# A change to a kernel

A Trainium2 kernel in raw Bass for eight cores. Each change is traced through the code before it is run; then its result is given, and at the end why.

## The inputs

From the reference program:

~~~python
kernel_name = 'mk_seq_postln_d1_jaxref_4096_dffe32'
def setup_inputs(seed: int = 0):
    np.random.seed(seed)
    _w = jnp.asarray
    def _L0_attn_setup():
        import jax, jax.numpy as jnp
        import numpy as np
        EMB_DIM = 4096
        N_HEADS = 32
        QKV_DIM = EMB_DIM // N_HEADS
        B, S = (4, 4096)
        key = jax.random.key(seed)
        ks = jax.random.split(key, 7)
        std = 1.0 / np.sqrt(EMB_DIM)
        x = jax.random.normal(ks[0], (B, S, EMB_DIM), dtype=jnp.float32)
        Wq = jax.random.normal(ks[1], (EMB_DIM, QKV_DIM, N_HEADS), dtype=jnp.float32) * std
        bq = jnp.zeros((QKV_DIM, N_HEADS), dtype=jnp.float32)
        Wk = jax.random.normal(ks[2], (EMB_DIM, QKV_DIM, 1), dtype=jnp.float32) * std
        bk = jnp.zeros((QKV_DIM, 1), dtype=jnp.float32)
        Wv = jax.random.normal(ks[3], (EMB_DIM, QKV_DIM, 1), dtype=jnp.float32) * std
        bv = jnp.zeros((QKV_DIM, 1), dtype=jnp.float32)
        return {'x': x, 'Wq': Wq, 'bq': bq, 'Wk': Wk, 'bk': bk, 'Wv': Wv, 'bv': bv}
    _L0_attn_in = _L0_attn_setup()
    def _L0_ffn_setup():
        import jax, jax.numpy as jnp
        import numpy as np
        SCALING = 32.0 / 16.0
        key = jax.random.key(seed)
        ks = jax.random.split(key, 7)
        B, T, D, O, R, E = (4, 2048, 4096, 4096, 16, 8)
        x = jax.random.normal(ks[0], (B, T, D), dtype=jnp.float32)
        base_W = jax.random.normal(ks[1], (O, D), dtype=jnp.float32) * D ** (-0.5)
        base_b = jax.random.normal(ks[2], (O,), dtype=jnp.float32) * 0.01
        router_W = jax.random.normal(ks[3], (2 * E - 1, D), dtype=jnp.float32) * D ** (-0.5)
        router_b = jax.random.normal(ks[4], (2 * E - 1,), dtype=jnp.float32) * 0.01
        A = jax.random.normal(ks[5], (E, R, D), dtype=jnp.float32) * D ** (-0.5)
        Bm = jax.random.normal(ks[6], (E, O, R), dtype=jnp.float32) * R ** (-0.5)
        assigned_idx = 0
        others = [i for i in range(E) if i != assigned_idx]
        expert_map = jnp.array([assigned_idx] * E + others, dtype=jnp.int32)
        return {'x': x, 'base_W': base_W, 'base_b': base_b, 'router_W': router_W, 'router_b': router_b, 'A': A, 'B': Bm, 'expert_map': expert_map}
    _L0_ffn_in = _L0_ffn_setup()
    _d = {
        "L0_attn_x": _L0_attn_in["x"],
        "L0_attn_Wq": _L0_attn_in["Wq"],
        "L0_attn_bq": _L0_attn_in["bq"],
        "L0_attn_Wk": _L0_attn_in["Wk"],
        "L0_attn_bk": _L0_attn_in["bk"],
        "L0_attn_Wv": _L0_attn_in["Wv"],
        "L0_attn_bv": _L0_attn_in["bv"],
        "L0_ffn_base_W": _L0_ffn_in["base_W"],
        "L0_ffn_base_b": _L0_ffn_in["base_b"],
        "L0_ffn_router_W": _L0_ffn_in["router_W"],
        "L0_ffn_router_b": _L0_ffn_in["router_b"],
        "L0_ffn_A": _L0_ffn_in["A"],
        "L0_ffn_B": _L0_ffn_in["B"],
        "L0_ffn_expert_map": _L0_ffn_in["expert_map"],
    }
    _x0 = _d["L0_attn_x"]
    _d["L0_attn_x"] = jax.random.normal(jax.random.fold_in(jax.random.key(seed), 1), (2, 8192, 4096), dtype=_x0.dtype)
    del _x0
    return _d
~~~

## The kernel

This version passes the check below. Parts that the changes do not touch are left out, as marked.

~~~python
from contextlib import ExitStack
import numpy as np
import ml_dtypes
import concourse.bass as bass
import concourse.mybir as mybir
from concourse.bass_utils import run_bass_kernel_spmd
F32 = mybir.dt.float32
BF16 = mybir.dt.bfloat16
I32 = mybir.dt.int32
AF = mybir.ActivationFunctionType
ALU = mybir.AluOpType
AX = mybir.AxisListType
NT = 2048
T = 16
NCH = 32
# ... lines 16 to 23 left out
NSTEP = 8 * T
ZCOLS = 13 * HW
NJ = 6
# ... lines 27 to 32 left out
    def inc(self, instr, amount=1):
        instr.then_inc(self.h, amount)
        self.n += amount
        return self.n
# ... lines 37 to 76 left out
JOBS = [("z", h, t, False) for h, t in ahead_order()]
NA = len(JOBS)
JOBS += [("z", h, t, o) for h, t, o in BESIDE]
NB = len(JOBS)
# ... lines 81 to 89 left out
NJOB = len(JOBS)
# ... lines 91 to 95 left out
for _k, (_kind, _h, _t, _o) in enumerate(JOBS):
# ... lines 97 to 112 left out
for _h in range(NHS):
    TURN[_h] = sum(1 for g in range(_h) if SLOT[g] == SLOT[_h])
START = np.concatenate([[0], np.cumsum([gemm_mms(n) for n in range(NSTEP)])]).tolist()
def done_step(k):
    e = (k - NA + 1) * NCH
    return next(n for n in range(NSTEP) if START[n + 1] >= e)
# ... lines 119 to 121 left out
W_TILE = {h: (done_step(FINAL[h - 2]) + 2) // 8 + 1 for h in (9, 10, 11, 12)}
assert max(W_TILE.values()) < T, W_TILE
# ... lines 124 to 131 stand in the diff
        return nc.dram_tensor(name, shape, dt, kind=kind).ap()
    xt_d = dram("xt", [T, 128, D])
    wq_d = dram("wq", [NCH, 128, D])
    wk_d = dram("wk", [128, NCH, 128])
    wv_d = dram("wv", [128, NCH, 128])
# ... lines 137 to 139 left out
    wt_d = dram("wt", [NHS, 128, NCH, HW])
    bb_d = dram("bb", [D])
    ar_d = dram("ar", [128, NCH, 143])
# ... lines 143 to 153 left out
    dmask_h = nc.inline_tensor(bf(np.repeat(dm, 128, axis=1)), "c_dmask")
    low = (p % 32 < 16).astype(np.float32)
    m4 = (p[:, None] % 4 == np.arange(4)[None, :]).astype(np.float32)
    sel_h = nc.inline_tensor(
        np.ascontiguousarray(np.concatenate([low[:, None], 1.0 - low[:, None], m4], axis=1)), "c_sel")
# ... lines 159 to 161 left out
    with st:
# ... lines 163 to 167 left out
        def place(at, *what):
            for name, n, dt in what:
                sz = n * (2 if dt is BF16 else 4)
                mem[name] = nc.alloc_sbuf_tensor_at(name, [128, n], dt, offset=at)
                at += (sz + 31) // 32 * 32
            assert at <= top, (what[-1][0], at, top)
            return at
        at = place(base0, ("xT", T * D, BF16))
        wat = at
        at = place(at, ("w0", NCH * HW, BF16), ("w1", NCH * HW, BF16))
        at = place(at, ("wr", SUMMED * HW, BF16), ("std", T, F32), ("ep2", T, F32),
# ... lines 179 to 181 left out
        at = place(regQ, ("qk", T * 256, BF16))
        place(regQ, *[(f"wqs{i}", 2048, BF16) for i in range(4)])
        regT = at
        at = place(regT + 8192, ("wqk", NCH * 258, BF16), ("wv", NCH * 128, BF16),
                   ("biasqk", 256, F32))
        regV = at
        at = place(regV, ("vT", NT, BF16))
# ... lines 189 to 203 stand in the diff
              ("rst", T, F32), ("epsc", 1, F32), ("bvc", 1, F32), ("bqc", 1, F32),
              ("bqs", 32, F32))
        c1 = place(regT, ("btb", D, BF16), ("bb8", D, BF16))
        regC = c1
        c1 = place(regC, ("arw", NCH * 143, BF16))
        c1 = place(c1, ("ars0", 143, F32), ("ars1", 143, F32), ("ars2", 143, F32))
        assert c1 <= regV, (c1, regV)
        c2 = place(regV, ("rbb", 15, F32), ("iota", 120, BF16), ("emi", 15, I32), ("emf", 15, F32),
                   ("oh", 120, F32),
                   ("lg0", 15, F32), ("lg1", 15, F32), ("nmx0", 1, F32), ("nmx1", 1, F32),
                   ("er0", 15, F32), ("er1", 15, F32), ("sme0", 1, F32), ("sme1", 1, F32),
                   ("rcp", 1, F32), ("m8", 8, F32), ("rest", 15, F32), ("ps", 15, F32),
                   ("w8x", 120, F32), ("w8", 8, F32), ("hb0", 128, BF16), ("hb1", 128, BF16))
        assert c2 <= regV + 2 * NT, (c2, regV)
        place(regC, ("w2", NCH * HW, BF16))
        f1 = regC + NCH * HW * 2
        place(f1, ("tm0", 512, F32), ("tm1", 512, F32), *[(f"yo{i}", 512, F32) for i in range(3)])
        w2at = regC
        w12n = (w2at - (wat + NCH * HW * 2)) // 2 + NCH * HW
        w12h = nc.alloc_sbuf_tensor_at("w12", [128, w12n], BF16, offset=wat + NCH * HW * 2)
# ... lines 224 to 234 left out
        xT = m["xT"].rearrange("p (t c n) -> p t c n", t=T, c=NCH)
        W = [m[f"w{i}"].rearrange("p (c n) -> p c n", c=NCH) for i in range(3)]
        wqk = m["wqk"].rearrange("p (c n) -> p c n", c=NCH)
        wv = m["wv"].rearrange("p (c n) -> p c n", c=NCH)
        arw = m["arw"].rearrange("p (c n) -> p c n", c=NCH)
        qk = m["qk"].rearrange("p (t n) -> p t n", t=T)
        bn2 = m["bn2"].rearrange("p (t n) -> p t n", t=T)
        vT, WRt, idm, idf = m["vT"], m["wr"], m["idm"], m["idf"]
        QE = [m["qe0"], m["qe1"]]
        PB = [m["p0"], m["p1"]]
        KM = [[m["km00"], m["km01"]], [m["km10"], m["km11"]]]
        QM = [m["qm0"], m["qm1"]]
        low_, high_ = m["sel"][:, 0:1], m["sel"][:, 1:2]
# ... lines 248 to 259 left out
        s_id = mk("s_id"); s_bq = mk("s_bq"); s_bqr = mk("s_bqr"); s_scr = mk("s_scr")
# ... lines 261 to 272 left out
        s_q = mk("s_q"); s_qe = mk("s_qe"); s_vq = mk("s_vq"); s_ve = mk("s_ve")
        s_c2 = mk("s_c2"); s_pz = mk("s_pz")
        s_km = mk("s_km"); s_vm = mk("s_vm"); s_qx = mk("s_qx"); s_s = mk("s_s")
        s_ex = mk("s_ex"); s_nd = mk("s_nd"); s_xt = mk("s_xt"); s_tr = mk("s_tr")
# ... lines 277 to 279 left out
        s_ar = mk("s_ar"); s_bt = mk("s_bt"); s_c3 = mk("s_c3"); s_b8 = mk("s_b8")
# ... lines 281 to 289 left out
        def evicted(eng, k):
            if k in BY_ACT:
                eng.wait_ge(s_ge.h, BY_ACT[k] + 1)
            elif k in BY_DVE:
                eng.wait_ge(s_gd.h, BY_DVE[k] + 1)
# ... lines 295 to 303 stand in the diff
                def load_w(h):
                    s = SLOT[h]
# ... lines 306 to 330 left out
                for i in range(NQP):
# ... lines 332 to 335 left out
                        g.wait_ge(s_wqr.h, i - 3)
                    c, half = i // 2, i % 2
# ... lines 338 to 345 stand in the diff
                    s_pz.inc(g.memset(m[f"vm{i}"], 0.0))
                g.wait_ge(s_pz.h, 4)
                for i in range(2):
# ... lines 349 to 362 stand in the diff
                        g.wait_ge(s_nd.h, 4 * (H - 1))
                    dst = bass.AP(mem[f"vm{H % 2}"], 0, [[512, 128], [132, 4], [32, 4], [1, 4]])
# ... lines 365 to 371 stand in the diff
                    for h in W_TILE:
                        if W_TILE[h] == a:
                            load_w(h)
                    if a + 1 < T:
                        km(a + 1)
                        vm(2 * a + 2)
                        vm(2 * a + 3)
                g.wait_ge(s_nd.h, NSTEP)
# ... lines 380 to 383 left out
                s_b8.inc(g.dma_start(m["bb8"], bb_d.unsqueeze(0).to_broadcast([128, D])), 16)
# ... lines 385 to 389 left out
                for i in range(NJ * T):
                    t, j = i // NJ, i % NJ
# ... lines 392 to 397 left out
                    s_ca.inc(g.tensor_tensor(piece, m[f"tm{i % 2}"], piece, ALU.add))
            @blk.sync
            def _(sy):
                s_id.inc(sy.dma_start(idm, id_h.ap()), 16)
                s_id.inc(sy.dma_start(idf, idf_h.ap()), 16)
                s_id.inc(sy.dma_start(m["sel"], sel_h.ap()), 16)
                s_bq.inc(sy.dma_start(m["bqs"], bq_d), 16)
                s_bv.inc(sy.dma_start(m["bvc"], bv_d.unsqueeze(1)), 16)
                sy.wait_ge(s_bqr.h, 1)
                s_scr.inc(sy.dma_start(scr_b.unsqueeze(1), m["bqc"]), 16)
                sy.wait_ge(s_scr.h, 16)
                s_bqk.inc(sy.dma_start(m["biasqk"][:, 0:128],
                                       scr_b.unsqueeze(0).to_broadcast([128, 128])), 16)
                s_bqk.inc(sy.dma_start(m["biasqk"][:, 128:256],
                                       bk_d.unsqueeze(0).to_broadcast([128, 128])), 16)
                def store_z(k):
                    kind, h, t, o = JOBS[k]
                    evicted(sy, k)
                    ring, zo = (r_za, f"za{k % NZA}") if k < NA else (r_z, f"zo{(STORE[k] - NA) % 4}")
# ... lines 417 to 432 stand in the diff
                    r_za.landed(sy, i)
                for i in range(NSTORE - NA - 4, NSTORE - NA):
                    r_z.landed(sy, i)
                def load_row(t):
                    if t < 6:
                        sy.wait_ge(s_vv.h, t + 1)
                    elif t < 12:
                        sy.wait_ge(s_y.h, 8 * (t - 6) + 8)
                    else:
                        sy.wait_ge(s_vv.h, t - 5)
                    r = slice(t * 128, t * 128 + 128)
                    s_row[t % 6][0].inc(sy.dma_start(rows[t][:, 0:1536], z_d[r, 0:1536]), 16)
                    s_row[t % 6][1].inc(sy.dma_start(rows[t][:, 1536:ZCOLS], z_d[r, 1536:ZCOLS]), 16)
                def store_y(t):
                    for q in range(8):
                        dst = y_d[t * 128:t * 128 + 128, q * 512:q * 512 + 512]
                        if t < 12:
                            sy.wait_ge(s_y.h, 8 * t + q + 1)
                            r_y.issue(sy, dst, m[f"yo{(8 * t + q) % 3}"])
                        elif t < T - 1:
                            sy.wait_ge(s_y.h, 8 * t + q + 1)
                            r_y8.issue(sy, dst, y8[q])
                        else:
                            if q % 2 == 0:
                                sy.wait_ge(s_y.h, 8 * t + q // 2 + 1)
                            else:
                                sy.wait_ge(s_yv.h, q // 2 + 1)
                            r_y8.issue(sy, dst, y8[q])
                load_row(0)
                load_row(1)
# ... lines 463 to 470 stand in the diff
                    r_y8.landed(sy, i)
            @blk.tensor
            def _(te):
                def mm(k, c):
# ... lines 475 to 492 left out
                    if kind == "ar":
                        ins = te.matmul(out[:, 0:143], xT[:, t, c, :], arw[:, c, :],
                                        start=(c == 0), stop=(c == NCH - 1))
                        if c == NCH - 1:
                            s_g.inc(ins)
                        return
                    ins = te.matmul(out[:, 0:HW], xT[:, t, c, :], W[SLOT[h]][:, c, :],
                                    start=(c == 0), stop=(kind == "z" and c == NCH - 1))
                    if c < NCH - 1:
# ... lines 502 to 509 left out
                def values(gq):
# ... lines 511 to 513 left out
                    if gq >= 2:
                        te.wait_ge(s_ve.h, gq - 1)
# ... lines 516 to 528 left out
                for t in range(T):
                    if t >= 2:
                        te.wait_ge(s_qe.h, t - 1)
# ... lines 532 to 535 left out
                def scores(n):
                    a, hf, s = n // 8, (n // 4) % 2, n % 4
                    if s == 0:
                        te.wait_ge(s_km.h, 2 * a + 2)
                        te.wait_ge(s_qx.h, 2 * a + hf + 1)
                    if n >= 1:
                        te.wait_ge(s_ex.h, 2 * n)
                    else:
                        te.wait_ge(s_qe.h, T)
# ... lines 545 to 549 left out
                def reduce_p(n):
                    H, s = n // 4, n % 4
                    te.wait_ge(s_ex.h, 2 * n + 2)
                    if s == 0:
                        te.wait_ge(s_vm.h, H + 1)
                        if H == 0:
                            te.wait_ge(s_pz.h, 6)
                            te.wait_ge(s_ve.h, 4)
                        else:
                            te.wait_ge(s_xt.h, H)
                    for g in range(4):
                        b = (s * 4 + g) * 32
                        ins = te.matmul(pN[32 * g:32 * g + 32, :], m[f"vm{H % 2}"][:, b:b + 32],
                                        PB[n % 2][:, g * 512:g * 512 + 512],
                                        start=(s == 0), stop=(s == 3))
                    s_nd.inc(ins)
                def turn_e(H):
                    te.wait_ge(s_xt.h, H + 1)
                    if H == 0:
                        te.wait_ge(s_id.h, 48)
                        te.wait_ge(s_ve.h, 4)
# ... lines 571 to 577 left out
                def mean_o(a):
                    te.wait_ge(s_dv.h, 2 * a + 2)
                    te.wait_ge(s_sx.h, a + 1)
                    te.matmul(pM[:, 0:128], m["onef"], m[f"ou{a % 2}"], start=True, stop=False)
                    s_mn.inc(te.matmul(pM[:, 0:128], m["sxb"], idf, start=False, stop=True))
                def var_x(a, after):
                    te.wait_ge(s_sq.h, a + 1)
                    te.wait_ge(s_dv.h, after)
                    te.matmul(pM, m["oneb"], m["sr0"], start=True, stop=False)
                    s_vr.inc(te.matmul(pM, m["oneb"], m["sr1"], start=False, stop=True))
# ... lines 588 to 592 left out
                        te.wait_ge(s_vs.h, T)
                    s_ht.inc(te.matmul(pM[:, 0:128], m[f"hb{t % 2}"], idm, start=True, stop=True))
                k, c = NA, 0
# ... lines 596 to 604 stand in the diff
                            k, c = k + 1, 0
                        if x == 9:
                            if i == 1 and a >= 1:
                                turn_e(2 * a - 1)
                            if i == 2 and a >= 1:
# ... lines 610 to 624 stand in the diff
                        if k == NB + 5 and c == 24:
                            te.wait_ge(s_ot.h, T)
                            var_x(T - 1, 2 * T)
# ... lines 628 to 631 left out
                def unit_u(t):
                    out = pF[t % 2]
                    if t < 2:
                        evicted(te, NJOB - 2 + t)
                        assert (NJOB - 2 + t) % 2 == t % 2
                    else:
                        te.wait_ge(s_ue.h, t - 1)
                    for c in range(NCH):
# ... lines 640 to 649 left out
                        if t >= 2 and c in SLOTS_U:
                            slot(t, SLOTS_U.index(c))
                    s_u.inc(te.matmul(out, hwT(t), m["btb"][:, 13 * HW:15 * HW],
                                      start=False, stop=True))
                def unit_v(t):
# ... lines 655 to 661 left out
                    for c in range(NCH):
                        if t == 0:
                            if c % 8 == 0:
                                w_landed(te, 15, c // 8)
                            if c == 30:
# ... lines 667 to 673 stand in the diff
                    t, j = i // NJ, i % NJ
                    bank = pC[i % 4]
                    if i >= 4:
                        te.wait_ge(s_ct.h, i - 3)
                    else:
                        te.wait_ge(s_ex.h, 2 * NSTEP)
# ... lines 680 to 689 left out
                def slot(t, q):
                    todo = corr_jobs(t)
                    if q < len(todo):
                        corr(todo[q])
# ... lines 694 to 702 left out
            def _(sc):
# ... lines 704 to 729 left out
                def expo(n):
                    sc.wait_ge(s_s.h, n + 1)
                    if n >= 2:
                        sc.wait_ge(s_nd.h, n - 1)
# ... lines 734 to 804 left out
            def _(v):
                def put(ins):
                    s_v.inc(ins)
                def own():
                    v.wait_ge(s_v.h, s_v.n)
                def eye(h):
                    w_landed(v, h, (2 * h) // 8)
                    if h == 0:
                        v.wait_ge(s_id.h, 48)
                    if h in (13, 14):
                        at_ = bass.AP(w12h, (h - 13) * (w12n - NCH * HW) + 2 * h * HW,
                                      [[w12n, 128], [HW + 128, 2], [1, 128]])
                    else:
                        at_ = bass.AP(mem[f"w{SLOT[h]}"], 2 * h * HW,
                                      [[NCH * HW, 128], [HW + 128, 2], [1, 128]])
                    s_eye.inc(v.tensor_tensor(at_, at_, idm.unsqueeze(1).to_broadcast([128, 2, 128]),
                                              ALU.add))
                def sum_w(h, j):
                    if j == 0:
                        v.wait_ge(s_eye.h, h + 1)
                        for q in range(4):
                            w_landed(v, h, q)
                    src = W[SLOT[h]][:, :, 64 * j:64 * j + 64].rearrange("p c n -> p n c")
                    s_wr.inc(v.reduce_sum(WRt[:, h * HW + 64 * j:h * HW + 64 * j + 64], src,
                                          axis=AX.X))
                v.memset(m["epsc"], EPS)
                v.wait_ge(s_bq.h, 16)
                s_bqr.inc(v.reduce_sum(m["bqc"], m["bqs"], axis=AX.X))
                eye(0)
                eye(1)
                for h in range(2):
                    for j in range(4):
                        sum_w(h, j)
                for i in range(NQP):
# ... lines 839 to 843 left out
                    src = m[f"wqs{i % 4}"].rearrange("p (d h) -> p d h", h=32)
                    s_wqr.inc(v.reduce_sum(wqk[:, c, 64 * half:64 * half + 64], src, axis=AX.X))
# ... lines 846 to 851 stand in the diff
                    v.wait_ge(s_q.h, t + 1)
                    put(v.tensor_scalar(out=m["sxn"][:, t:t + 1], in0=pS[t % 2][:, 256:257],
                                        scalar1=-1.0 / D, scalar2=None, op0=ALU.mult))
                    s_qe.inc(v.tensor_tensor(qk[:, t, :], pS[t % 2][:, 0:256], m["biasqk"],
                                             ALU.add))
                    if t == 2:
                        eye(7)
                    if t == 10:
# ... lines 860 to 900 stand in the diff
                    put(v.tensor_scalar(out=e, in0=pN[:, 0:128], scalar1=m4_[0], scalar2=None,
                                        op0=ALU.mult))
                    for j in range(1, 4):
                        own()
                        ins = v.scalar_tensor_tensor(e, pN[:, j * 128:j * 128 + 128], m4_[j], e,
                                                     ALU.mult, ALU.add)
                        if j < 3:
                            put(ins)
                        else:
                            s_xt.inc(ins)
                def div(H):
                    a, hf = H // 2, H % 2
                    v.wait_ge(s_tr.h, H + 1)
                    both = pM[:, 0:128].rearrange("p (g c) -> p g c", g=4)
                    rc = m["rc"].rearrange("p (g c) -> p g c", g=4)
                    put(v.reciprocal(rc, both[:, :, 16:32]))
                    own()
                    ou = m[f"ou{a % 2}"].rearrange("p (g f c) -> p f g c", g=4, f=2)[:, hf]
                    s_dv.inc(v.tensor_tensor(ou, both[:, :, 0:16], rc, ALU.mult))
                    if hf == 0:
                        if a >= 1:
                            v.wait_ge(s_mn.h, a)
                        s_sx.inc(v.tensor_copy(m["sxb"],
                                               m["sxn"][:, a:a + 1].to_broadcast([128, 128])))
                def finish_o(a):
                    v.wait_ge(s_mn.h, a + 1)
                    s_ot.inc(v.tensor_tensor(oT(a), m[f"ou{a % 2}"], pM[:, 0:128], ALU.add))
                def fold(a):
                    v.wait_ge(s_ot.h, a + 1)
                    v.wait_ge(s_g.h, RAWEND[a] + 1)
                    s_fold.inc(v.tensor_tensor(xT[:, a, :, :], xT[:, a, :, :],
                                               oT(a).unsqueeze(1).to_broadcast([128, NCH, 128]),
                                               ALU.add))
                def squares(a):
                    v.wait_ge(s_fold.h, a + 1)
                    if a >= 1:
                        v.wait_ge(s_vs.h, a)
                    for half in range(2):
                        src = xT[:, a, 16 * half:16 * half + 16, :]
                        sq = m["sq"].rearrange("p (c n) -> p c n", c=16)
                        own()
                        put(v.tensor_tensor(sq, src, src, ALU.mult))
                        own()
                        put(v.tensor_tensor(m["sq"][:, 0:1024], m["sq"][:, 0:1024],
                                            m["sq"][:, 1024:2048], ALU.add))
                        own()
                        if a >= 1 and half == 0:
                            v.wait_ge(s_vr.h, a)
                        ins = v.tensor_tensor(m[f"sr{half}"], m["sq"][:, 0:512],
                                              m["sq"][:, 512:1024], ALU.add)
                        if half == 0:
                            put(ins)
                        else:
                            s_sq.inc(ins)
                    v.wait_ge(s_sq.h, a + 1)
                def variance(a):
                    v.wait_ge(s_vr.h, a + 1)
                    own()
                    s_vs.inc(v.scalar_tensor_tensor(
                        m["sq"][:, 0:512].rearrange("p (c n) -> p c n", c=4),
                        pM.rearrange("p (c n) -> p c n", c=4), 1.0,
                        idm.unsqueeze(1).to_broadcast([128, 4, 128]), ALU.mult, ALU.mult,
                        accum_out=m["var1"][:, a:a + 1]))
                    v.wait_ge(s_vs.h, a + 1)
# ... lines 965 to 977 stand in the diff
                        prep(a + 1)
                    if a >= 1:
                        finish_o(a - 1)
                        fold(a - 1)
                    extract(2 * a)
                    if a + 1 < T:
                        expand(a + 1, 0)
                    div(2 * a)
                    if a >= 1:
                        squares(a - 1)
                    for h in SUM_AT:
                        if a == SUM_AT[h]:
                            eye(h)
                        if SUM_AT[h] <= a < SUM_AT[h] + 4:
                            sum_w(h, a - SUM_AT[h])
# ... lines 993 to 1000 stand in the diff
                    if t >= 2:
                        v.wait_ge(s_er.h, t - 1)
# ... lines 1003 to 1006 left out
                    put(v.scalar_tensor_tensor(m[f"lg{t % 2}"], ars[:, 128:143],
                                               m["rst"][:, t:t + 1], m["rbb"], ALU.mult, ALU.add))
                    own()
                    s_nmx.inc(v.reduce_max(m[f"nmx{t % 2}"], m[f"lg{t % 2}"], axis=AX.X,
                                           negate=True))
                def gate_b(t):
                    ars, er = m[f"ars{t % 3}"], m[f"er{t % 2}"]
                    v.wait_ge(s_er.h, t + 1)
                    own()
                    if t >= 1:
                        v.wait_ge(s_hw.h, t)
                    put(v.reciprocal(m["rcp"], m[f"sme{t % 2}"]))
                    put(v.max(m["m8"], er))
                    own()
                    put(v.match_replace(m["rest"], m["m8"], er, 0.0))
                    own()
                    put(v.tensor_tensor(m["ps"], er, m["rest"], ALU.subtract))
                    own()
                    put(v.tensor_tensor(m["w8x"].rearrange("p (e n) -> p e n", e=8),
                                        m["oh"].rearrange("p (e n) -> p e n", e=8),
                                        m["ps"].unsqueeze(1).to_broadcast([128, 8, 15]),
                                        ALU.mult))
                    own()
                    put(v.reduce_sum(m["w8"], m["w8x"].rearrange("p (e n) -> p e n", e=8),
                                     axis=AX.X))
                    own()
                    if t >= 2:
                        v.wait_ge(s_ht.h, t - 1)
                    s_hw.inc(v.scalar_tensor_tensor(
                        m[f"hb{t % 2}"].rearrange("p (e r) -> p e r", e=8),
                        ars[:, 0:128].rearrange("p (e r) -> p e r", e=8), m["rcp"],
                        m["w8"].unsqueeze(2).to_broadcast([128, 8, 16]), ALU.mult, ALU.mult))
                def evict_d(k):
                    kind, h, t, o = JOBS[k]
                    i = STORE[k] - NA
# ... lines 1042 to 1046 left out
                    s_gd.inc(v.scalar_tensor_tensor(zo, m["bb8"][:, h * HW:h * HW + HW],
                                                    m["std"][:, t:t + 1], pF[k % 2][:, 0:HW],
                                                    ALU.mult, ALU.add))
# ... lines 1050 to 1056 stand in the diff
                put(v.tensor_tensor(m["oh"].rearrange("p (e n) -> p e n", e=8),
                                    m["iota"].rearrange("p (e n) -> p e n", e=8),
                                    m["emf"].unsqueeze(1).to_broadcast([128, 8, 15]),
                                    ALU.is_equal))
# ... lines 1061 to 1069 stand in the diff
                    if kind == "ar":
                        gate_a(t)
                        if held is not None:
# ... lines 1073 to 1078 left out
                    if k == NB + 5:
                        variance(T - 1)
                    if kind == "d" and t == 9:
                        eye(13)
                def norm(t):
                    own()
                    s_mv.inc(v.bn_aggr(m["mv2"][:, 2 * t:2 * t + 2], bn2[:, t, :]))
                    v.wait_ge(s_mv.h, 2 * t + 1)
                    s_mv.inc(v.tensor_scalar(out=m["nmn"][:, t:t + 1], in0=m["mv2"][:, 2 * t:2 * t + 1],
                                             scalar1=-1.0, scalar2=None, op0=ALU.mult))
                def corr_a(i):
                    t, j = i // NJ, i % NJ
# ... lines 1091 to 1093 left out
                    s_ct.inc(v.scalar_tensor_tensor(m[f"tm{i % 2}"], m["bb8"][:, j * 512:j * 512 + 512],
                                                    m["std"][:, t:t + 1], pC[i % 4],
                                                    ALU.mult, ALU.add))
                def corr_b(i):
                    t, j = i // NJ, i % NJ
                    v.wait_ge(s_ca.h, i + 1)
                    put(v.bn_stats(bn2[:, t, 6 * j:6 * j + 6], rows[t][:, j * 512:j * 512 + 512]))
                def end_u(t):
                    v.wait_ge(s_u.h, t + 1)
                    dst = rows[t][:, 13 * HW:15 * HW]
                    s_ue.inc(v.scalar_tensor_tensor(dst, m["bb8"][:, 13 * HW:15 * HW],
                                                    m["std"][:, t:t + 1], pF[t % 2],
                                                    ALU.mult, ALU.add))
                    v.wait_ge(s_ue.h, t + 1)
                    put(v.bn_stats(bn2[:, t, 42:48], dst))
                def end_v(t):
                    v.wait_ge(s_vv.h, t + 1)
                    dst = rows[t][:, 15 * HW:16 * HW]
                    s_vve.inc(v.scalar_tensor_tensor(dst, m["bb8"][:, 15 * HW:16 * HW],
                                                     m["std"][:, t:t + 1], pV[t % 2][:, 0:HW],
                                                     ALU.mult, ALU.add))
                    v.wait_ge(s_vve.h, t + 1)
                    put(v.bn_stats(bn2[:, t, 48:54], dst))
# ... lines 1117 to 1127 left out
                    end_u(t)
                    end_v(t)
# ... lines 1130 to 1151 stand in the diff
                v.wait_ge(s_n2.h, T)
                for q in range(1, 8, 2):
                    r_y8.landed(v, 8 * 2 + q)
                    s_yv.inc(v.tensor_scalar(out=y8[q], in0=rows[T - 1][:, q * 512:q * 512 + 512],
                                             scalar1=m["rs2"][:, T - 1:T],
                                             scalar2=m["nm2"][:, T - 1:T],
                                             op0=ALU.mult, op1=ALU.add))
    return nc
def _stage(inputs):
# ... lines 1161 to 1168 left out
    ar = np.concatenate([np.asarray(inputs["L0_ffn_A"], np.float32).reshape(128, D),
                         np.asarray(inputs["L0_ffn_router_W"], np.float32)], axis=0)
# ... lines 1171 to 1196 left out
~~~

## The check

Each version is built for the chip and then run in the instruction-level simulator with its race detector on. The run must end, and the outputs must be finite and agree with the reference within bounds. A version can fail by a data race, a semaphore race, a deadlock, NaN or inf, wrong values, a read of memory that it has not written, or a refusal by the build. The simulator fills memory that was never written with NaN and refuses most reads of bytes that still belong to an earlier tile. The race detector takes semaphore waits and drains, with what follows from them, as order. Queue order serves between TensorE's matmuls and transposes, except in the row-tile case below; on another engine it does not order a compute instruction's write after an earlier compute instruction's read, whatever the distance. It also counts as data races, when nothing orders them, two engines on one PSUM bank and 32-partition quadrant, reads included; two matmuls from different row tiles of one tiling mode into one bank and quadrant; and two Pool instructions in which different Q7 cores both read or both write the same 16 partitions, the cores being counted from each operand's start partition. A wait on an engine's compute instruction covers its earlier compute instructions. Most reads of SBUF or PSUM bytes last written under another tensor's name are refused, padding included.

## Change 1, to the kernel above

~~~diff
--- before.py
+++ after.py
@@ -124,8 +124,12 @@
 SUM_AT = {9: W_TILE[9] + 1, 10: W_TILE[10] + 1}
 def row_home(t):
     return t if t < 6 else t - 6
-SLOTS_U = (4, 10, 16, 22, 28)
-SLOTS_V = (8, 20)
+SLOTS_U = (4, 9, 14, 19, 24, 29)
+SLOTS_V = (10, 21)
+PER = [0, 0, 7, 7, 7] + [8] * 9 + [3, 0]
+assert sum(PER) == NJ * T
+ROWS_AFTER = {0: [3], 1: [4], 2: [5], 3: [6], 4: [7], 5: [8], 6: [9, 10], 7: [11], 8: [12],
+              9: [13], 10: [14], 11: [15]}
 def build_program():
     nc = bass.Bass("TRN2", target_bir_lowering=False, dynamic_dma_scratch_size=4096)
     def dram(name, shape, dt=F32, kind="ExternalInput"):
@@ -189,15 +193,18 @@
         place(at, *[(f"za{i}", HW, BF16) for i in range(NZA)])
         at = place(at, *[(f"zo{i}", HW, BF16) for i in range(4)])
         b1 = place(regT, ("qe0", 2048, BF16), ("qe1", 2048, BF16), ("p0", 2048, BF16),
-                   ("p1", 2048, BF16), ("dmask", 2048, BF16),
-                   ("vm0", 512, BF16), ("vm1", 512, BF16),
+                   ("p1", 2048, BF16), ("sq", 2048, BF16), ("vm0", 512, BF16), ("vm1", 512, BF16),
+                   ("e0", 128, F32), ("e1", 128, F32), ("ou0", 128, F32), ("ou1", 128, F32))
+        wvat = regT + 8192 + NCH * 258 * 2
+        assert b1 <= wvat
+        b1 = place(wvat, ("dmask", 2048, BF16),
                    *[(f"km{i}{x}", 128, BF16) for i in range(2) for x in range(2)],
-                   ("qm0", 128, BF16), ("qm1", 128, BF16))
-        b1 = place(b1, ("nm", 128, BF16), ("nmsw", 128, BF16), ("tq0", 128, BF16),
-                   ("tq1", 128, BF16), ("t1q", 128, F32), ("e0", 128, F32), ("e1", 128, F32),
-                   ("ou0", 128, F32), ("ou1", 128, F32), ("rc", 64, F32), ("kmx", 1, F32),
-                   ("kmn", 1, F32), ("onef", 128, F32), ("oneb", 128, BF16), ("sxb", 128, F32),
-                   ("sq", 2048, BF16))
+                   ("qm0", 128, BF16), ("qm1", 128, BF16), ("nm", 128, BF16),
+                   ("nmsw", 128, BF16), ("tq0", 128, BF16), ("tq1", 128, BF16),
+                   ("t1q", 128, F32), ("kmx", 1, F32), ("kmn", 1, F32))
+        assert b1 <= wvat + NCH * 128 * 2
+        b1 = place(b1, ("rc", 64, F32), ("onef", 128, F32), ("oneb", 128, BF16),
+                   ("sxb", 128, F32))
         assert b1 <= regV, (b1, regV)
         place(at, ("sr0", 512, BF16), ("sr1", 512, BF16), ("idm", 128, BF16), ("idf", 128, F32),
               ("sel", 6, F32), ("sxn", T, F32), ("var1", T, F32), ("lnv", T, F32),
@@ -295,9 +302,7 @@
             else:
                 eng.wait_ge(s_ga.h, BY_AR[k] + 1)
         def corr_jobs(t):
-            if t < 2:
-                return range(0)
-            return range(min(7 * (t - 2), NJ * T), min(7 * (t - 1), NJ * T))
+            return range(sum(PER[:t]), sum(PER[:t + 1]))
         with nc.Block() as blk:
             @blk.gpsimd
             def _(g):
@@ -338,8 +343,19 @@
                     r_wq.issue(g, m[f"wqs{i % 4}"], wq_d[c, :, half * 2048:half * 2048 + 2048])
                 load_w(7)
                 load_w(8)
+                def km(a):
+                    if a >= 2:
+                        g.wait_ge(s_s.h, 8 * (a - 1))
+                    k_ = qk[:, a, 128:256]
+                    s_km.inc(g.tensor_scalar(out=KM[a % 2][0], in0=k_, scalar1=low_, scalar2=high_,
+                                             op0=ALU.mult, op1=ALU.add))
+                    s_km.inc(g.tensor_scalar(out=KM[a % 2][1], in0=k_, scalar1=high_, scalar2=low_,
+                                             op0=ALU.mult, op1=ALU.add))
+                g.wait_ge(s_ve.h, 4)
+                g.wait_ge(s_id.h, 48)
+                g.wait_ge(s_qe.h, 1)
+                km(0)
                 g.wait_ge(s_qe.h, T)
-                g.wait_ge(s_ve.h, 4)
                 s_pz.inc(g.memset(m["onef"], -1.0 / 128))
                 s_pz.inc(g.memset(m["oneb"], 1.0))
                 for i in range(2):
@@ -349,14 +365,6 @@
                     dst = bass.AP(mem[f"vm{i}"], 16, [[512, 128], [132, 4], [32, 4], [1, 4]])
                     s_pz.inc(g.memset(dst, 1.0))
                 g.wait_ge(s_pz.h, 6)
-                def km(a):
-                    if a >= 2:
-                        g.wait_ge(s_s.h, 8 * (a - 1))
-                    k_ = qk[:, a, 128:256]
-                    s_km.inc(g.tensor_scalar(out=KM[a % 2][0], in0=k_, scalar1=low_, scalar2=high_,
-                                             op0=ALU.mult, op1=ALU.add))
-                    s_km.inc(g.tensor_scalar(out=KM[a % 2][1], in0=k_, scalar1=high_, scalar2=low_,
-                                             op0=ALU.mult, op1=ALU.add))
                 def vm(H):
                     a, hf = H // 2, H % 2
                     if H >= 2:
@@ -365,7 +373,6 @@
                     src = vT[:, a * 128:a * 128 + 128].rearrange(
                         "p (g f s j) -> p f s g j", g=4, f=2, s=4)[:, hf]
                     s_vm.inc(g.tensor_copy(dst, src))
-                km(0)
                 vm(0)
                 vm(1)
                 for a in range(T):
@@ -417,16 +424,16 @@
                     ring.issue(sy, z_d[t * 128:t * 128 + 128, h * HW:h * HW + HW], m[zo])
                 for k in range(NA):
                     store_z(k)
-                sy.wait_ge(s_qe.h, T)
-                sy.wait_ge(s_ve.h, 4)
-                s_c2.inc(sy.dma_start(m["dmask"], dmask_h.ap()), 16)
-                for k in range(NA, NB):
+                    if k == NA - 20:
+                        sy.wait_ge(s_ve.h, 4)
+                        s_c2.inc(sy.dma_start(m["dmask"], dmask_h.ap()), 16)
+                for k in range(NA, NB - 6):
                     store_z(k)
-                sy.wait_ge(s_nd.h, NSTEP)
+                sy.wait_ge(s_vm.h, 2 * T)
                 s_c3.inc(sy.dma_start(m["iota"], iota_h.ap()), 16)
                 s_c3.inc(sy.dma_start(m["rbb"], rb_d.unsqueeze(0).to_broadcast([128, 15])), 16)
                 s_c3.inc(sy.dma_start(m["emi"], em_d.unsqueeze(0).to_broadcast([128, 15])), 16)
-                for k in range(NB, NJOB):
+                for k in range(NB - 6, NJOB):
                     if k in STORE:
                         store_z(k)
                 for i in range(NA - NZA, NA):
@@ -463,8 +470,8 @@
                 load_row(2)
                 for t in range(T):
                     store_y(t)
-                    if t + 3 < T:
-                        load_row(t + 3)
+                    for x in ROWS_AFTER.get(t, []):
+                        load_row(x)
                 for i in range(12 * 8 - 3, 12 * 8):
                     r_y.landed(sy, i)
                 for i in range(3 * 8, 4 * 8):
@@ -596,9 +603,11 @@
                 for n in range(NSTEP):
                     a, i = n // 8, n % 8
                     scores(n)
-                    if n >= 1:
+                    if n >= 1 and n % 4 != 1:
                         reduce_p(n - 1)
                     for x in range(gemm_mms(n)):
+                        if n % 4 == 1 and x == 8:
+                            reduce_p(n - 1)
                         mm(k, c)
                         c += 1
                         if c == NCH:
@@ -610,15 +619,17 @@
                                 mean_o(a - 1)
                             if i == 5:
                                 turn_e(2 * a)
-                            if i == 7 and a >= 1:
-                                var_x(a - 1, 2 * a + 1)
+                            if i == 0 and a >= 2:
+                                var_x(a - 2, 2 * a - 1)
                 assert k == NB and c == 0
                 reduce_p(NSTEP - 1)
                 for k in range(NB, NJOB):
                     kind, h, t, o = JOBS[k]
                     for c in range(NCH):
                         mm(k, c)
-                        if k == NB and c == 16:
+                        if k == NB and c == 8:
+                            var_x(T - 2, 2 * T - 1)
+                        if k == NB and c == 28:
                             turn_e(2 * T - 1)
                         if k == NB + 1 and c == 16:
                             mean_o(T - 1)
@@ -667,7 +678,7 @@
                                 te.wait_ge(s_eye.h, 16)
                         te.matmul(out, xT[:, t, c, :], W[0][:, c, :], start=(c == 0), stop=False)
                         if t >= 2 and c in SLOTS_V:
-                            slot(t, 5 + SLOTS_V.index(c))
+                            slot(t, len(SLOTS_U) + SLOTS_V.index(c))
                     s_vv.inc(te.matmul(out, hwT(t), m["btb"][:, 15 * HW:16 * HW],
                                        start=False, stop=True))
                 def corr(i):
@@ -846,6 +857,34 @@
                     for h in W_BEFORE:
                         if 0 <= i - W_BEFORE[h] < 4:
                             sum_w(h, i - W_BEFORE[h])
+                swap = [(x + 16) % 32 for x in range(32)]
+                def prep(a):
+                    q_, k_ = qk[:, a, 0:128], qk[:, a, 128:256]
+                    put(v.tensor_reduce(m["kmx"], k_, axis=AX.X, op=ALU.max, negate=True))
+                    put(v.tensor_reduce(m["kmn"], k_, axis=AX.X, op=ALU.min, negate=True))
+                    own()
+                    put(v.tensor_scalar(out=m["t1q"], in0=q_, scalar1=m["kmx"], scalar2=None,
+                                        op0=ALU.mult))
+                    own()
+                    put(v.scalar_tensor_tensor(m["nm"], q_, m["kmn"], m["t1q"], ALU.mult, ALU.min))
+                    own()
+                    put(v.stream_shuffle(m["nmsw"], m["nm"], swap))
+                    own()
+                    put(v.tensor_scalar(out=m["tq0"], in0=m["nmsw"], scalar1=high_, scalar2=None,
+                                        op0=ALU.mult))
+                    put(v.tensor_scalar(out=m["tq1"], in0=m["nmsw"], scalar1=low_, scalar2=None,
+                                        op0=ALU.mult))
+                    own()
+                    put(v.scalar_tensor_tensor(QM[0], q_, low_, m["tq0"], ALU.mult, ALU.add))
+                    put(v.scalar_tensor_tensor(QM[1], q_, high_, m["tq1"], ALU.mult, ALU.add))
+                def expand(a, hf):
+                    own()
+                    if a >= 1:
+                        v.wait_ge(s_s.h, 8 * (a - 1) + 4 * hf + 4)
+                    s_qx.inc(v.tensor_tensor(
+                        QE[hf].rearrange("p (j d) -> p j d", j=16),
+                        QM[hf].unsqueeze(1).to_broadcast([128, 16, 128]),
+                        m["dmask"].rearrange("p (j d) -> p j d", j=16), ALU.mult))
                 v.wait_ge(s_bqk.h, 32)
                 v.wait_ge(s_wqr.h, NQP)
                 for t in range(T):
@@ -860,41 +899,18 @@
                         eye(8)
                     if t in (3, 5, 7, 9):
                         sum_w(7, (t - 3) // 2)
-                    if t in (11, 13, 15):
+                    if t in (11, 13):
                         sum_w(8, (t - 11) // 2)
+                    if t == 12:
+                        v.wait_ge(s_qe.h, T - 3)
+                        v.wait_ge(s_ve.h, 4)
+                        v.wait_ge(s_c2.h, 16)
+                        prep(0)
+                    if t >= 14:
+                        expand(0, t - 14)
                 v.wait_ge(s_qe.h, T)
                 for i in range(NA - NZA, NA):
                     r_za.landed(v, i)
-                v.wait_ge(s_ve.h, 4)
-                v.wait_ge(s_c2.h, 16)
-                swap = [(x + 16) % 32 for x in range(32)]
-                def prep(a):
-                    q_, k_ = qk[:, a, 0:128], qk[:, a, 128:256]
-                    put(v.tensor_reduce(m["kmx"], k_, axis=AX.X, op=ALU.max, negate=True))
-                    put(v.tensor_reduce(m["kmn"], k_, axis=AX.X, op=ALU.min, negate=True))
-                    own()
-                    put(v.tensor_scalar(out=m["t1q"], in0=q_, scalar1=m["kmx"], scalar2=None,
-                                        op0=ALU.mult))
-                    own()
-                    put(v.scalar_tensor_tensor(m["nm"], q_, m["kmn"], m["t1q"], ALU.mult, ALU.min))
-                    own()
-                    put(v.stream_shuffle(m["nmsw"], m["nm"], swap))
-                    own()
-                    put(v.tensor_scalar(out=m["tq0"], in0=m["nmsw"], scalar1=high_, scalar2=None,
-                                        op0=ALU.mult))
-                    put(v.tensor_scalar(out=m["tq1"], in0=m["nmsw"], scalar1=low_, scalar2=None,
-                                        op0=ALU.mult))
-                    own()
-                    put(v.scalar_tensor_tensor(QM[0], q_, low_, m["tq0"], ALU.mult, ALU.add))
-                    put(v.scalar_tensor_tensor(QM[1], q_, high_, m["tq1"], ALU.mult, ALU.add))
-                def expand(a, hf):
-                    own()
-                    if a >= 1:
-                        v.wait_ge(s_s.h, 8 * (a - 1) + 4 * hf + 4)
-                    s_qx.inc(v.tensor_tensor(
-                        QE[hf].rearrange("p (j d) -> p j d", j=16),
-                        QM[hf].unsqueeze(1).to_broadcast([128, 16, 128]),
-                        m["dmask"].rearrange("p (j d) -> p j d", j=16), ALU.mult))
                 def extract(H):
                     e = m[f"e{H % 2}"]
                     v.wait_ge(s_nd.h, 4 * H + 4)
@@ -965,13 +981,13 @@
                     put(v.tensor_scalar(out=m["ep2"][:, a:a + 1], in0=m["var1"][:, a:a + 1],
                                         scalar1=EPS / D, scalar2=EPS * EPS, op0=ALU.mult,
                                         op1=ALU.add))
-                prep(0)
-                expand(0, 0)
-                sum_w(8, 3)
                 for a in range(T):
                     if a >= 1:
                         extract(2 * a - 1)
-                    expand(a, 1)
+                    if a >= 2:
+                        variance(a - 2)
+                    if a >= 1:
+                        expand(a, 1)
                     if a >= 1:
                         div(2 * a - 1)
                     if a + 1 < T:
@@ -993,8 +1009,9 @@
                     for h in (11, 12):
                         if a == min(W_TILE[h] + 1, T - 1):
                             eye(h)
-                    if a >= 1:
-                        variance(a - 1)
+                    if a == 0:
+                        sum_w(8, 2)
+                        sum_w(8, 3)
                 def gate_a(t):
                     k = next(x for x in BY_AR if JOBS[x][2] == t)
                     v.wait_ge(s_g.h, k + 1)
@@ -1050,7 +1067,11 @@
                     v.wait_ge(s_gd.h, t + 1)
                     s_bd.inc(v.bn_stats(bn2[:, t, 36:42], zo))
                 extract(2 * T - 1)
+                variance(T - 2)
                 div(2 * T - 1)
+                finish_o(T - 1)
+                fold(T - 1)
+                squares(T - 1)
                 v.wait_ge(s_c3.h, 48)
                 put(v.tensor_copy(m["emf"], m["emi"]))
                 own()
@@ -1061,9 +1082,6 @@
                 own()
                 put(v.tensor_scalar(out=m["oh"], in0=m["oh"], scalar1=2.0, scalar2=None,
                                     op0=ALU.mult))
-                finish_o(T - 1)
-                fold(T - 1)
-                squares(T - 1)
                 held = None
                 for k in range(NB, NJOB):
                     kind, h, t, o = JOBS[k]
@@ -1130,22 +1148,28 @@
                 last_b = -1
                 normed = 0
                 for t in range(2, T):
-                    for x, i in enumerate(corr_jobs(t)):
+                    todo = list(corr_jobs(t))
+                    for x, i in enumerate(todo):
                         corr_a(i)
                         if i >= 1:
                             corr_b(i - 1)
                             last_b = i - 1
-                        if x == 4 and t >= 6:
+                        if x == 5 and t >= 6:
                             home_free(t)
                             end_u(t)
-                        if normed < t and last_b == NJ * normed + NJ - 1:
+                        if normed < t and last_b >= NJ * normed + NJ - 1:
                             norm(normed)
                             normed += 1
-                    if t < 6:
+                    if todo and todo[-1] == NJ * T - 1:
+                        corr_b(NJ * T - 1)
+                        last_b = NJ * T - 1
+                    if t < 6 or len(todo) < 6:
                         home_free(t)
                         end_u(t)
                     end_v(t)
-                corr_b(NJ * T - 1)
+                    if t >= 6 and normed == t and last_b >= NJ * normed + NJ - 1:
+                        norm(normed)
+                        normed += 1
                 while normed < T:
                     norm(normed)
                     normed += 1
~~~

### Trace

1. The hunks in the diff's order.
   - `SLOTS_U`, `SLOTS_V`, `PER`, `ROWS_AFTER`: correction schedule and row loads.
   - Layout: `sq`, `e0/1`, `ou0/1` move up beside `p1`; `dmask`, `km`, `qm`, `nm`, `tq`, `t1q` move into the bytes of `wv`; `rc`, `onef`, `oneb`, `sxb` follow.
   - `corr_jobs` indexes `PER`.
   - Pool: `km(0)` runs after `s_ve` 4, `s_id` 48, `s_qe` 1.
   - Sync: `dmask` goes out after store `NA - 20`; the `s_c3` loads wait on `s_vm` 2T.
   - Sync: rows follow `ROWS_AFTER`.
   - TensorE: `reduce_p` is delayed at `n % 4 == 1`; `var_x` moves one step later; the tail points move.
   - `unit_v` slot numbering.
   - VectorE: `prep(0)` and `expand(0, *)` enter the projection loop; `variance` and the tail are reordered; `sum_w(8, 2..3)` moves.
   - Final loop: `end_u`, `norm` and the last `corr_b` move.

2. Schedule constants. `PER` sums to 21 + 72 + 3 = 96 = 6·16. At most 8 jobs per unit meet 6 + 2 slots. Unit 2 takes i = 0..6, unit 8 takes 45..52, unit 13 takes 85..92, unit 14 takes 93..95. With 3 jobs at t = 14, `len(todo) < 6` calls `end_u`, so x == 5 is not needed. Rows 3..15 each occur once in `ROWS_AFTER`. Row 15 follows `store_y(11)`; its first correction, i = 90, is in unit 13, after row 11's corrections (66..71) in units 10 and 11. No cycle is visible.

3. Byte offsets from `regT`. `qe0`, `qe1` 0–8192; `p0`, `p1` to 16384; `sq` 16384–20480; `vm0/1` to 22528; `e0/1` to 23552; `ou0/1` to 24576. `wvat` is 8192 + 16512 = 24704, so the first assertion holds. From `wvat`: `dmask` 4096, `km` 1024, `qm` 512, four bf16 tiles 1024, `t1q` 512, two scalars 64: 7232, under 8192. Then `rc` to 7488, `onef` to 8000, `oneb` to 8256, `sxb` to 8768. `biasqk` spans 8192–9216 and `regV` follows, so space holds.

4. Do the early writes hit live projection data? `qe0/1` lie on `wqs2/3`; VectorE waits `s_wqr` `NQP` before. `dmask`, `qm` and `km` lie on `wv`, and each writer waits `s_ve` 4. `oneb` and `sxb` touch `biasqk`, but the memset follows `s_qe` T and `sxb` comes later still. `p0`, on `wqk`, is written only after `scores(0)`, which waits `s_qe` T. These close.

5. Can the `s_ve` waits inside the ahead phase hang? The call sites of `values` are left out; if they lie before job `NA - 20` plus the ring depth, there is no cycle. Nothing printed shows otherwise.

6. VectorE `prep(0)`. At t == 12 `s_qe` stands at 13 = `T - 3`; `s_c2` 16 covers `dmask`; the `own()` in `expand` covers `QM`. `s_qx` goes 1, 2, then `expand(1, 0)` makes 3, as `scores` expects. `prep(1)` rewrites `QM` only after an `own()` on puts later than `expand(0, 1)`, which covers that read.

7. `var_x` and pM. Formerly `var_x(a-1, 2a+1)` sat at i = 7, between `turn_e(2a)` and `turn_e(2a+1)`. Now `var_x(a-2, 2a-1)` at i = 0 sits between `turn_e(2a-2)` and `turn_e(2a-1)`: the same place after renumbering. `variance(a-2)` precedes `squares(a-1)`, whose `s_vs` a-1 is then met. At the tail, `var_x(14, 31)` at `NB` c 8 precedes `turn_e(31)` at c 28. Delayed `reduce_p(n-1)` still precedes x == 9; `expo(n+1)` waits `s_nd` n. This order is unharmed.

8. `s_c3` on `vT`. Every `vm` read is done at `s_vm` 32. `vm(31)` needs `s_nd` 120, reached at step 120. ACT needs store `NB - 6` only when evicting `NB - 2`, which finishes with one job's 32 matmuls left. With ten or more matmuls a step that lies past step 120. No hang follows.

9. What later tiles overlay the moved buffers? `regC` is unchanged: `btb` and `bb8` take 16384 bytes, then `place(regC, ("arw", NCH * 143, BF16))` takes 9152: 16384–25536. Then `ars0..2` reach 27264. In the old layout `arw` covered `dmask`, `vm`, `km`, `qm`, `nm`, `tq` and part of `t1q` (16384–25600), all dead once `s_nd` reached `NSTEP`. In the new one it covers all of `sq`, `vm`, `e0/1` and `ou0/1`, and the start of `dmask`.

10. Are `sq`, `e` and `ou` dead at that point? After `s_nd` 128, VectorE runs `extract(31)`, which writes `e1`; TensorE reads it in `turn_e(31)` at `NB` c 28. `div(31)` writes `ou1`, `mean_o(15)` and `finish_o(15)` read it, `squares(15)` writes and reads `sq`, and `variance(15)` writes `sq` at `NB + 5`. All are later than `s_nd` 128.

11. When is `arw` filled? `ar_d` is F32 and `arw` BF16, a cast; the Trainium skill's DMA page allows a cast only on the GpSimd path. The Pool stream shows `g.wait_ge(s_nd.h, NSTEP)`, then four lines left out, then `bb8`. The exact line is hidden, but the old overlay needed just `s_nd` `NSTEP`, and the diff adds no wait there. A hidden wait that covers the last uses of `sq`, `e1` and `ou1` would be required; no printed line supplies one.

12. Could the tail order cover it? `s_nd` 128 also releases `extract(31)`, so the DMA and that chain start together from one event. The DMA may land in `e1`, `ou1` or `sq` during their last use, and `variance(15)` could overwrite `arw` itself. Waits by VectorE on `s_c3` concern other bytes. The suspicion stands.

13. Weighing. The early starts, pM order and final loop close on printed lines. The `arw` overlay on `sq`, `e1` and `ou1` is certain in bytes, and the known wait ends too early. The forecast is a data race between the `arw` load and the last tile's `extract`/`div`/`squares`; the remaining doubt is the hidden load line and the place of `values`.

Verdict before the run: it fails with a data race (chance of passing: 17 in 100).

### Result

The version failed with a data race.

~~~text
RaceCondition: Single-core race (core 0)
WRITE(arw_120) without proper synchronization with prior op READ(sq_80) which is DVE instruction #679, but this WRITE is only synchronized with DVE instructions through #671. The current op is SDMA packets on SWDGE queue 0 (qPoolDynamic) engines 0,1,2,3,4,5,6,7,8,9,10,11,12,13,14,15 (#139 on engine 0).
Prior Instruction I-15868 : DVE TensorTensor out=[dt.bfloat16@sq_80_set:[[2048, 128], [1, 1024]]] in=[dt.bfloat16@sq_80_set:[[2048, 128], [1, 1024]], dt.bfloat16@sq_80_set+1024:[[2048, 128], [1, 1024]]] op=AluOpType.add  update:S[s_v]++1
Current Instruction I-522 :  PL DMACopy out=[dt.bfloat16@arw_120_set:[[4576, 128], [1, 2288]]] in=[dt.float32@ar_set:[[4576, 128], [1, 2288]]] queue=qPoolDynamic mode=Copy oob_is_err=True cce_op=AluOpType.bypass single_packet=False ant_dge_precooked=False  update:S[s_ar]+=16
~~~

## Trying a fix

Steps 9 to 12 found it: the `arw` load waits through DVE #671, likely `extract(30)`; the `sq` read #679 is likely in `squares(14)`. The bytes must differ: a longer Pool wait would also hold `bb8`. `e1`, `ou1`, `rc`, `onef`, `oneb` and `sxb` need the same protection.

~~~diff
--- before.py
+++ after.py
@@ -194,6 +194,8 @@
         at = place(at, *[(f"zo{i}", HW, BF16) for i in range(4)])
         b1 = place(regT, ("qe0", 2048, BF16), ("qe1", 2048, BF16), ("p0", 2048, BF16),
-                   ("p1", 2048, BF16), ("sq", 2048, BF16), ("vm0", 512, BF16), ("vm1", 512, BF16),
-                   ("e0", 128, F32), ("e1", 128, F32), ("ou0", 128, F32), ("ou1", 128, F32))
+                   ("p1", 2048, BF16), ("sq", 2048, BF16), ("e1", 128, F32), ("ou1", 128, F32),
+                   ("rc", 64, F32), ("onef", 128, F32), ("oneb", 128, BF16), ("sxb", 128, F32))
+        deadat = b1
+        b1 = place(deadat, ("ou0", 128, F32), ("vm1", 512, BF16))
         wvat = regT + 8192 + NCH * 258 * 2
         assert b1 <= wvat
@@ -204,6 +206,5 @@
                    ("t1q", 128, F32), ("kmx", 1, F32), ("kmn", 1, F32))
         assert b1 <= wvat + NCH * 128 * 2
-        b1 = place(b1, ("rc", 64, F32), ("onef", 128, F32), ("oneb", 128, BF16),
-                   ("sxb", 128, F32))
+        b1 = place(b1, ("vm0", 512, BF16), ("e0", 128, F32))
         assert b1 <= regV, (b1, regV)
         place(at, ("sr0", 512, BF16), ("sr1", 512, BF16), ("idm", 128, BF16), ("idf", 128, F32),
@@ -213,6 +214,7 @@
         c1 = place(regT, ("btb", D, BF16), ("bb8", D, BF16))
         regC = c1
-        c1 = place(regC, ("arw", NCH * 143, BF16))
-        c1 = place(c1, ("ars0", 143, F32), ("ars1", 143, F32), ("ars2", 143, F32))
+        c1 = place(deadat, ("ars2", 143, F32))
+        assert c1 <= wvat, (c1, wvat)
+        c1 = place(wvat, ("arw", NCH * 143, BF16))
         assert c1 <= regV, (c1, regV)
         c2 = place(regV, ("rbb", 15, F32), ("iota", 120, BF16), ("emi", 15, I32), ("emf", 15, F32),
@@ -221,5 +223,6 @@
                    ("er0", 15, F32), ("er1", 15, F32), ("sme0", 1, F32), ("sme1", 1, F32),
                    ("rcp", 1, F32), ("m8", 8, F32), ("rest", 15, F32), ("ps", 15, F32),
-                   ("w8x", 120, F32), ("w8", 8, F32), ("hb0", 128, BF16), ("hb1", 128, BF16))
+                   ("w8x", 120, F32), ("w8", 8, F32), ("hb0", 128, BF16), ("hb1", 128, BF16),
+                   ("ars0", 143, F32), ("ars1", 143, F32))
         assert c2 <= regV + 2 * NT, (c2, regV)
         place(regC, ("w2", NCH * HW, BF16))
~~~

Late tiles end at 23040 from `regT`; `arw` takes 24704 to 33856, over tiles dead at `s_nd` 128. `ars2` covers dead `ou0` and `vm1`; `ars0` and `ars1` bring `c2` to `regV` + 3680, under 4096. `vm0` and `e0` touch `biasqk` only after `s_qe` T. The early starts keep their bytes. The main doubt is the hidden wait of the `w2` load, which now covers `ars2` and `sq` in its first half, and any second fault. Chance of passing: 77 in 100.

The patched version passed the check.

The pass confirms that the new bytes cure the overlap under this check; the version was not run on a chip. No wait is added and the early starts stay. "need the same protection" is too wide for the failing version: there `rc`, `onef`, `oneb` and `sxb` began at 31936, clear of `arw`; they had to move because the patch puts `arw` at `wvat`. "would also hold `bb8`" guesses that the left-out load precedes it. "The bytes must differ" is not shown: a wait that covers the later uses of `sq`, `e1` and `ou1` would also order the load, unless a job that needs `arw` comes before those uses, and the order of those jobs is left out. The `w2` wait stays hidden, and no run tested the `ars` moves alone.

## Why change 1 failed

The deciding rule, in the Trainium skill's architecture page, is that engines run in parallel and unsynchronised access to the same memory needs a semaphore. In the passing kernel `sq` lay at `regT` + 29248..33344, beyond `arw` and `ars2` (end 27264), so distance in bytes protected it, not a wait. A chip would be harmed: the load can replace squares in use, and later `sq` writes can replace loaded `arw` weights.

The trace in hindsight. Steps 9 to 12 decided it: the byte overlay and the early `s_nd` wait. Step 13 named "the last tile's `extract`/`div`/`squares`"; the reported read is likely in `squares(14)`, the tile before. Step 10 likewise lists only uses after `s_nd` 128 and leaves out `squares(14)`, which that wait does not order. The result settles step 11's doubt: no left-out wait covers the load, and it is a Pool-queue cast from float32. Step 5 rested on left-out lines and step 8 on an assumed ten matmuls a step. The patched version leaves both orders as they were and ran to its end, so neither hangs in it.

To carry over. When scratch tiles move inside a region that a later load overlays, compare each tile's new byte range with that load and, where they overlap, check that what the load waits for, directly or through other engines, covers the tile's last use, including the still-running work of the tile before the last.
